# A change to a kernel

A Trainium2 kernel in raw Bass. Each change is traced through the code before it is run; then its result is given, and at the end why.

## The inputs

The reference program's inputs, by name, type and shape:

~~~text
x: float32 [16, 256, 128]
ctx_768: float32 [16, 64, 96]
L0_attn_Wq: float32 [128, 128]
L0_attn_bq: float32 [128]
L0_attn_Wk: float32 [128, 128]
L0_attn_bk: float32 [128]
L0_attn_Wv: float32 [128, 128]
L0_attn_bv: float32 [128]
L0_attn_Wo: float32 [128, 128]
L0_attn_bo: float32 [128]
L0_xattn_Wq: float32 [128, 128]
L0_xattn_bq: float32 [128]
L0_xattn_Wk: float32 [96, 128]
L0_xattn_bk: float32 [128]
L0_xattn_Wv: float32 [96, 128]
L0_xattn_bv: float32 [128]
L0_xattn_W1: float32 [128, 256]
L0_xattn_b1: float32 [256]
L0_xattn_W2: float32 [256, 128]
L0_xattn_b2: float32 [128]
L0_ffn_router_w: float32 [16, 128]
L0_ffn_gate_up_w: float32 [16, 128, 256]
L0_ffn_down_w: float32 [16, 128, 128]
L0_ffn_shared_gate_w: float32 [256, 128]
L0_ffn_shared_up_w: float32 [256, 128]
L0_ffn_shared_down_w: float32 [128, 256]
~~~

## The kernel

This version passes the check below. Parts that the changes do not touch are left out, as marked.

~~~python
import numpy as np
import concourse.bass as bass
from concourse import mybir
from contextlib import ExitStack
F32 = mybir.dt.float32
BF16 = mybir.dt.bfloat16
I32 = mybir.dt.int32
U32 = mybir.dt.uint32
ACT = mybir.ActivationFunctionType
ALU = mybir.AluOpType
AX = mybir.AxisListType
B, S, E = 16, 256, 128
M, EC = 64, 96
H, D = 16, 8
BLOCK, NGLOB = 64, 8
NB = S // BLOCK
PAIRS = H // 2
NT = B * S // 128
NE, TOPK, ED, SD = 16, 2, 128, 256
CAP = B * S + 128
# ... lines 21 to 27 stand in the diff
RUNS = [(GLOBALS[0], 1, 1, 0), (GLOBALS[1], GLOBALS[3] - GLOBALS[1], 4, 1), (GLOBALS[2], GLOBALS[4] - GLOBALS[2], 3, 5)]
G_ORDER = [a + s * i for a, s, c, _ in RUNS for i in range(c)]
assert sorted(G_ORDER) == GLOBALS
Q_PART = (0, 0, 0, 1, 1, 2)
K_PART = (0, 1, 2, 0, 1, 0)
NP = len(Q_PART)
# ... lines 34 to 36 left out
def constant_columns():
    p = np.arange(128)
    c = {}
    c["ident"] = np.eye(128)
# ... lines 41 to 51 left out
    c["experts"] = np.concatenate([np.tile(e, (128, 1)), np.tile(e * CAP, (128, 1)), p[:, None]], axis=1)
    c["ahead"] = np.concatenate([(p[:, None] < p[None, :]), np.ones((128, 128))], axis=1)
    return c
def shape_constants():
    p, t, k = np.arange(128)[:, None, None], np.arange(NT)[None, :, None], np.arange(TOPK)[None, None, :]
    row_of = ((t * 128 + p) * TOPK + k).reshape(128, NT * TOPK)
    return {"constants": np.concatenate(list(constant_columns().values()), axis=1).astype(np.float32),
            "row_of": np.concatenate([row_of, ROWS + 128 * np.arange(2 * NE)[None, :] + np.arange(128)[:, None]], axis=1).astype(np.int32)}
def at_least(eng, sem, value):
    if not isinstance(value, int) or value > 0:
        eng.wait_ge(sem, value)
def decoder(nc, t, out, phases="ABC"):
    ctx = ExitStack()
    with ctx:
        def sb(name, shape, dt=F32):
            return ctx.enter_context(nc.sbuf_tensor(name, shape, dt))
# ... lines 68 to 78 left out
        e_ = Sems("expert_")
        h_ = Sems("shared_")
        g_ = Sems("gather_")
        X = sb("x_rows", [128, NT, E])
        constants = sb("constants", list(t["constants"].shape))
        held, at = {}, 0
# ... lines 85 to 87 left out
        ident, same_head, outside, head_of_row = (held[n] for n in ("ident", "same_head", "outside", "head_of_row"))
# ... lines 89 to 106 left out
        wgu = sb("wgu", [E, NE, 2 * ED])
# ... lines 108 to 148 left out
        wd = kbd[0][:, :, :, :, :].rearrange("p j n a k -> p (j n a k)").bitcast(F32).rearrange("p (e c) -> p e c", c=E)
        zero_rows = sb("zero_rows", [128, 2 * NE - 1 + SLOT])
        row_of = sb("row_of", list(t["row_of"].shape), I32)
        st3, mv3 = sb("st3", [128, 2, 6]), sb("mv3", [128, 2, 2])
        veps3, rstd3 = sb("veps3", [128, 2]), sb("rstd3", [128, 2])
        xn3 = [sb(f"xn3_{i}", [128, 2, TOPK, SLOT]) for i in range(2)]
# ... lines 155 to 158 left out
        topf = sb("topf", [128, 2, TOPK])
        onehot = sb("onehot", [128, NT, TOPK, NE])
        topv = sb("topv", [128, NT, TOPK])
# ... lines 162 to 164 left out
        slots = sb("slots", [128, 2 * TOPK])
        picked = sb("picked", [128, 2, TOPK, NE])
        sloti = [sb(f"sloti{i}", [128, 2 * TOPK], I32) for i in range(2)]
        used = [sb(f"used{i}", [128, NE]) for i in range(2)]
        plan = sb("plan", [128, 6, NE])
        plani = sb("plani", [128, 2, NE], I32)
        tile_of = sb("tile_of", [128, 4])
        tails = sb("tails", [1, NE], I32)
# ... lines 173 to 194 stand in the diff
        ys = nc.dram_tensor("expert_out", (ROWS + 2 * NE * 128, E), F32, kind="Internal").ap()
        def loop2(eng, body, n):
            for k in (0, 1):
                body(k, 0, k)
            with eng.Fori(1, n // 2 - 1) as i:
                for k in (0, 1):
                    body(2 * i + k, i, k)
            for k in (0, 1):
# ... lines 203 to 226 stand in the diff
            with eng.Fori(alone // 2, B // 2 - 1) as i:
                body(2 * i, 0, True, True)
                body(2 * i + 1, 1, True, True)
            body(B - 2, 0, True, False)
            body(B - 1, 1, False, False)
        def numbers(eng, where, most):
            return nc.values_load_multi_w_load_instructions(where, engines=[eng.engine], min_val=0, max_val=most,
                                                            skip_runtime_bounds_check_because="the plan keeps them in range")[1]
        CROSS = "B" in phases
        def routed(b):
            return "C" in phases and (not isinstance(b, int) or 0 <= b < B)
        def wait_apart(eng, *waits):
            held = [(sem, v if isinstance(v, int) else eng.to_reg(v)) for sem, v in waits]
            eng.wait_ge(w_("began"), 1)
            for sem, v in held:
                at_least(eng, sem, v)
# ... lines 243 to 245 left out
        def _(sp):
            def load(dst, src, sem="weights", **how):
                sp.dma_start(dst, src, **how).then_inc(w_(sem), 16)
# ... lines 249 to 277 left out
            def regroup(s, b, p, keys):
                at = 0 if keys else S * p
                at_least(sp, s("pair"), 4 * (b - 1))
                for k in range(3):
                    sp.wait_ge(s("part"), 3 * b + k + 1)
                    for i in range(NP):
                        if Q_PART[i] == k:
                            sp.dma_start(qs[p][16 * i:16 * i + 16, :, :], part[:, k, at:at + S]).then_inc(s("got"), 16)
                        if keys and K_PART[i] == k:
                            sp.dma_start(kbd[p][16 * i:16 * i + 16].rearrange("r j n a k -> r j (n a k)"),
                                         part[:, k, S:3 * S]).then_inc(s("got"), 16)
                    if k == 0 and not keys:
                        sp.dma_start(ckbd[p][0:KROWS, :, :, :].rearrange("r j a k -> r j (a k)"),
                                     ck_scr[:, :, :, bass.ds(2 * M * b, 2 * M)].rearrange("i r j n -> (i r) j n")).then_inc(s("got"), 16)
                        at_least(sp, s("od"), b - 1)
                        sp.dma_start(cvbd[p][:, :, :], cvbd_all[:, bass.ds(b, 1), :, :].squeeze(1)).then_inc(s("got"), 16)
                wait_apart(sp, (s("got"), GOT[keys] * b + GOT[keys]))
            regroup(s_, 0, 0, True)
            sp.wait_ge(w_("ckpart"), 3)
            for i, k in enumerate(K_PART):
                sp.dma_start(ck_scr[i].rearrange("r j n -> (r j) n"), ckpart[:, k].rearrange("p b a k -> p (b a k)")).then_inc(w_("ck_put"), 16)
            sp.wait_ge(w_("ck_put"), 16 * NP)
            load(wgu[:, :, :], t["L0_ffn_gate_up_w"].rearrange("e c h -> c e h"), "experts")
            loop(sp, lambda b, p, one, two: one and regroup(s_, b + 1, 1 - p, True))
            if "B" in phases:
                sp.wait_ge(w_("cv"), 8)
                regroup(c_, 0, 0, False)
                sp.wait_ge(w_("set"), 5)
                for e in range(NE):
                    sp.dma_start(xs[NE * CAP + 128 * e:NE * CAP + 128 * (e + 1), :], zero_rows[:, NE + e:NE + e + SLOT]).then_inc(e_("zeros"), 16)
                sp.wait_ge(s_("pair"), 4 * B)
                load(wd, t["L0_ffn_down_w"].rearrange("e c h -> c e h"), "experts")
                loop(sp, lambda b, p, one, two: one and regroup(c_, b + 1, 1 - p, False))
            ov = out.rearrange("b (u p) c -> p (b u) c", p=128)
            if "C" not in phases:
                sp.wait_ge((c_ if "B" in phases else s_)("x_new"), B)
                sp.dma_start(ov, X[:, :, :]).then_inc(w_("stored"), 16)
                sp.wait_ge(w_("stored"), 16)
                return
            sp.wait_ge(r_("tails"), 1)
            with sp.Fori(0, NE // 4) as i:
                for q, end in enumerate(numbers(sp, tails[0:1, bass.ds(4 * i, 4)], NE * CAP - 128)):
                    sp.dma_start(xs[bass.ds(end, 128), :], zero_rows[:, bass.ds(4 * i + q, SLOT)]).then_inc(e_("zeros"), 16)
# ... lines 321 to 343 stand in the diff
        def _(pool):
            g = nc.gpsimd
            def rstd_of(s, b, mv=mv, veps=veps, rstd=rstd):
                wait_apart(pool, (s("aggr"), 2 * b + 2), (s("norm"), 2 * b))
                g.tensor_scalar(veps[:, :], mv[:, :, 1], EPS, None, ALU.add).then_inc(s("veps"), 1)
                pool.wait_ge(s("veps"), b + 1)
# ... lines 350 to 359 left out
            g.tensor_copy(identb[:, :], ident).then_inc(w_("ordered"), 1)
            g.memset(cvbd_all[:, :, :, :], 0.0).then_inc(w_("zeroed"), 1)
            g.memset(ck32, 0.0).then_inc(w_("zeroed"), 1)
            def add_bias(s, b, bias):
                pool.wait_ge(s("norm"), 2 * b + 2)
                g.tensor_tensor(X[:, bass.ds(2 * b, 2), :], X[:, bass.ds(2 * b, 2), :],
                                bias.unsqueeze(1).to_broadcast([128, 2, E]), ALU.add).then_inc(s("x_biased"), 1)
            def self_start(b, p):
                wait_apart(pool, (s_("xnT"), b + 1), (s_("vtok_ps"), b))
                for first, step, n, to in RUNS:
                    last = g.tensor_copy(xg[:, :, to:to + n],
                                         xnT[:, first:first + step * (n - 1) + 1:step].unsqueeze(1).to_broadcast([128, H, n]))
                last.then_inc(s_("xg"), 1)
                pool.wait_ge(s_("qk32"), 4 * b + 4)
                for dst, of in ((kg, k32), (qg, qkz)):
                    for first, step, n, to in RUNS:
                        src = of[p][:, first:first + step * (n - 1) + 1:step]
                        last = g.tensor_tensor(dst[p][:, :, to:to + n], src.unsqueeze(1).to_broadcast([128, H, n]),
                                               head_of_row[:, :].unsqueeze(2).to_broadcast([128, H, n]), ALU.mult)
                    last.then_inc(s_("kgqg"), 1)
            def self_body(b, p, one, two):
# ... lines 381 to 389 left out
                g.tensor_tensor(v, v, outside[:, :].unsqueeze(2).to_broadcast([128, NB, BLOCK]), ALU.mult).then_inc(s_("gmasked"), 1)
                wait_apart(pool, (s_("gq_rcp"), b + 1))
                g.tensor_scalar(pgq[:, :], pgq[:, :], gstat[:, 3:4], None, ALU.mult).then_inc(s_("gq_norm"), 1)
# ... lines 393 to 405 left out
            g.tensor_copy(zero_rows[:, E:E + 2 * NE].bitcast(I32), row_of[:, NT * TOPK:]).then_inc(w_("set"), 1)
# ... lines 407 to 413 left out
            if "B" in phases:
                def route_slots(b, p):
# ... lines 416 to 420 left out
                    for u in range(2):
                        g.tensor_tensor(picked[:, u, :, :], onehot[:, bass.ds(2 * b + u, 1), :, :].squeeze(1),
                                        rowpos[:, u, :].unsqueeze(1).to_broadcast([128, TOPK, NE]), ALU.mult).then_inc(r_("picked"), 1)
# ... lines 424 to 432 left out
                    g.tensor_copy(xn3[p][:, :, :, E:E + 1].rearrange("p u k o -> p (u k) o").bitcast(I32),
                                  row_of[:, bass.ds(4 * b, 4)].unsqueeze(2)).then_inc(r_("named"), 1)
                    g.tensor_copy(sloti[p][:, :], slots[:, :]).then_inc(r_("slot"), 1)
                def scatter(b, p):
                    wait_apart(pool, (r_("slot"), b + 1), (r_("named"), b + 1), (r_("twin"), b + 1), (r_("sent"), 64 * b))
                    for u in range(2):
                        for k in range(TOPK):
                            pool.indirect_dma_start(xs, bass.IndirectOffsetOnAxis(sloti[p][:, 2 * u + k:2 * u + k + 1], 0),
# ... lines 441 to 447 left out
                def cross_body(b, p, one, two):
                    add_bias(c_, b, rows[:, 1, :])
                    if two:
                        rstd_of(c_, b + 2)
                    route(b, p)
                loop(pool, cross_body, 4)
# ... lines 454 to 464 stand in the diff
            def context_biases():
                dve.wait_ge(w_("setup_ps"), 2)
                v.tensor_tensor(bo_[:, :], MISC[:, 0:E], rows[:, 0, :], ALU.add).then_inc(w_("bo_"), 1)
                v.tensor_tensor(cb1_[:, :], MISC[:, E:E + 2], cols[:, 6:8], ALU.add).then_inc(w_("bo_"), 1)
            def context_parts():
                dve.wait_ge(w_("ck32"), 4)
# ... lines 471 to 477 left out
            def stats(s, b, arrived, st=st, mv=mv):
                arrived(b)
                for u in range(2):
                    v.bn_stats(st[:, u, :], X[:, bass.ds(2 * b + u, 1), :].squeeze(1)).then_inc(s("stats"), 1)
# ... lines 482 to 484 left out
            def normalise(s, b):
                dve.wait_ge(s("rstd"), b + 1)
                at_least(dve, s("xT_ps"), b)
                for u in range(2):
                    v.tensor_scalar(xn[:, u, :], X[:, bass.ds(2 * b + u, 1), :].squeeze(1), mv[:, u, 0:1], rstd[:, u:u + 1],
                                    ALU.subtract, ALU.mult).then_inc(s("norm"), 1)
            def split_rest(s, b, p, n, at=0):
                r = res[:, 0:n]
                dve.wait_ge(s("part"), 3 * b + 1)
                v.tensor_tensor(r, qkz[p][:, 0:n], part[:, 0, at:at + n], ALU.subtract).then_inc(s("res"), 1)
                dve.wait_ge(s("res"), b + 1)
                v.tensor_copy(part[:, 1, at:at + n], r).then_inc(s("part"), 1)
                dve.wait_ge(s("part"), 3 * b + 2)
                v.tensor_tensor(part[:, 2, at:at + n], r, part[:, 1, at:at + n], ALU.subtract).then_inc(s("part"), 1)
            def row_max(s, b, u, half):
                use = 4 * b + 2 * u + half
                dve.wait_ge(s("scores"), use + 1)
                bank = P1[half]
                v.tensor_reduce(nmax[:, u, 8 * half:8 * half + 8], bank[:, :].rearrange("p (h k) -> p h k", k=64),
# ... lines 504 to 515 left out
            def attended(s, b):
# ... lines 517 to 519 left out
                v.tensor_tensor(attT[:, :], OD[:, 0:S], rden[:, :], ALU.mult).then_inc(s("attT"), 1)
# ... lines 521 to 525 left out
            def self_vg(b, p):
                dve.wait_ge(s_("vtok_ps"), b + 1)
                v.tensor_tensor(vg[p][:, :], A1[:, 2 * E:3 * E], same_head[:, :], ALU.mult).then_inc(s_("vg"), 1)
# ... lines 529 to 535 left out
            def self_body(b, p, one, two):
# ... lines 537 to 551 left out
                v.tensor_scalar(gstat[:, 1:2], gstat[:, 0:1], SCALE, None, ALU.mult).then_inc(s_("gq_bias"), 1)
# ... lines 553 to 569 left out
                elif CROSS:
                    dve.wait_ge(s_("xT_ps"), B)
# ... lines 572 to 574 left out
                v.tensor_tensor(gtmp[:, :, :], MISC[:, 0:128].rearrange("p (h g) -> p h g", g=NGLOB),
                                same_head[:, ::D].unsqueeze(2).to_broadcast([128, H, NGLOB]), ALU.mult).then_inc(s_("gtmp"), 1)
# ... lines 577 to 604 left out
            if "B" in phases:
                def cross_end(b):
                    dve.wait_ge(c_("y_ps"), b + 1)
# ... lines 608 to 611 left out
                def route_normalise(b, p):
# ... lines 613 to 616 left out
                    for u in range(2):
                        v.tensor_scalar(xn3[p][:, u, 0, 0:E], X[:, bass.ds(2 * b + u, 1), :].squeeze(1), mv3[:, u, 0:1],
                                        rstd3[:, u:u + 1], ALU.subtract, ALU.mult).then_inc(r_("norm"), 1)
                def route_pick(b):
# ... lines 621 to 628 left out
                    v.tensor_copy(topf[:, :, :], topi[:, :, 0:TOPK]).then_inc(r_("topf"), 1)
                    dve.wait_ge(r_("topf"), b + 1)
                    for u in range(2):
                        v.tensor_tensor(onehot[:, bass.ds(2 * b + u, 1), :, :].squeeze(1), number.unsqueeze(1).to_broadcast([128, TOPK, NE]),
                                        topf[:, u, :].unsqueeze(2).to_broadcast([128, TOPK, NE]), ALU.is_equal).then_inc(r_("onehot"), 1)
                    dve.wait_ge(r_("onehot"), 2 * b + 2)
                    oh = onehot[:, bass.ds(2 * b, 2), :, :]
# ... lines 636 to 643 left out
                def cross_body(b, p, one, two):
# ... lines 645 to 653 left out
                    if not isinstance(b, int) or b > 0:
# ... lines 655 to 667 left out
            if "C" in phases:
                def shared_gated(u, c, bank):
                    dve.wait_ge(h_("silu"), 2 * u + c + 1)
                    at_least(dve, h_("y_ps"), u)
                    v.tensor_tensor(shs[:, c, :], bank[:, :], sgs[:, c, :], ALU.mult).then_inc(h_("h"), 1)
                def shared_end(u, bank):
# ... lines 674 to 688 stand in the diff
                    step[0] += 1
                    ins.then_inc(r_("plan"), 1)
                    dve.wait_ge(r_("plan"), step[0])
                end = used[0]
                dve.wait_ge(r_("slot"), B)
                v.tensor_copy(tails[0:1, :], end[0:1, :]).then_inc(r_("tails"), 1)
# ... lines 695 to 699 left out
                then(v.tensor_tensor_scan(plan[:, CUM, :], plan[:, ONE, :], plan[:, TL, :], 0.0, ALU.mult, ALU.add))
                then(v.tensor_scalar(plan[:, MET, :], plan[:, CUM, :], experts[:, 2 * NE:2 * NE + 1], None, ALU.is_le))
                then(v.tensor_tensor(plan[:, AHEAD, :], plan[:, MET, :], plan[:, TL, :], ALU.mult))
                then(v.tensor_reduce(tile_of[:, 0:1], plan[:, MET, :], AX.X, ALU.add))
                then(v.tensor_reduce(tile_of[:, 1:2], plan[:, AHEAD, :], AX.X, ALU.add))
                then(v.tensor_tensor(tile_of[:, 2:3], experts[:, 2 * NE:2 * NE + 1], tile_of[:, 1:2], ALU.subtract))
                then(v.tensor_scalar(tile_of[:, 2:3], tile_of[:, 2:3], 128.0, None, ALU.mult))
# ... lines 707 to 738 stand in the diff
                    last.then_inc(g_("x_out"), 1)
                dve.wait_ge(h_("x"), B // 2)
                for b in range(B):
                    combine(b)
        @block.scalar
        def _(act):
            a_ = nc.scalar
            def context():
                act.wait_ge(w_("setup_ps"), 1)
                for i in range(2):
                    a_.copy(ctxT[:, 512 * i:512 * i + 512], PS[2 + i][0:EC, :]).then_inc(w_("ctxT"), 1)
                act.wait_ge(w_("zeroed"), 2)
                for i in range(2):
                    act.wait_ge(w_("setup_ps"), 2 + i + 1)
                    for a in range(2):
                        h = slice(64 * a, 64 * a + 64)
                        a_.activation(ck32[h, 8 * i:8 * i + 8, a, :], PS[4 + i][h, :].rearrange("p (b k) -> p b k", k=M), ACT.Identity,
                                      bias=cols[h, 4:5]).then_inc(w_("ck32"), 1)
                for i in range(4):
                    act.wait_ge(w_("setup_ps"), 4 + i + 1)
                    value_cells(a_, cvbd_all[:, 4 * i:4 * i + 4, :, :], PS[CV_BANKS[i]], w_("cv"))
                act.wait_ge(w_("setup_ps"), 9)
                a_.copy(rwT[:, :], PS[4][:, 0:NE]).then_inc(w_("turned"), 1)
                for i in range(2):
                    a_.copy(shT[:, 3 * i:3 * i + 3, :], PS[5 + i][:, 0:384].rearrange("p (i c) -> p i c", i=3)).then_inc(w_("turned"), 1)
            def self_start(b, p):
                act.wait_ge(s_("xT_ps"), b + 1)
                at_least(act, s_("vtok_ps"), b)
                a_.copy(xnT[:, :], A0[:, 0:S]).then_inc(s_("xnT"), 1)
            def first_part(s, b, p, n, made, got, at=0):
                act.wait_ge(s("qk32"), made)
                at_least(act, s("got"), got)
                a_.copy(part[:, 0, at:at + n], qkz[p][:, 0:n]).then_inc(s("part"), 1)
            def self_start2(b, p):
                act.wait_ge(s_("qk_ps"), 2 * b + 2)
                a_.activation(qkz[p][:, 0:S], A0[:, 0:S], ACT.Identity, bias=cols[:, 0:1]).then_inc(s_("qk32"), 1)
                kz = qkz[p][:, S:3 * S].rearrange("p (n a k) -> p n a k", a=2, k=BLOCK)
                for a in range(2):
                    h = slice(64 * a, 64 * a + 64)
                    a_.activation(kz[h, :, a, :], A0[h, S:2 * S].rearrange("p (n k) -> p n k", k=BLOCK), ACT.Identity,
                                  bias=cols[h, 1:2]).then_inc(s_("qk32"), 1)
                first_part(s_, b, p, 3 * S, 4 * b + 3, GOT[True] * b)
                a_.activation(k32[p][:, :], A0[:, S:2 * S], ACT.Identity, bias=cols[:, 1:2]).then_inc(s_("qk32"), 1)
            def self_start_values(b, p):
                act.wait_ge(s_("vdup_ps"), b + 1)
                value_cells(a_, vbd[p][:, :, :, :], A1, s_("vbd"))
            def self_start3(b, p):
                act.wait_ge(s_("vtok_ps"), b + 1)
                act.wait_ge(s_("vg"), b + 1)
                a_.copy(vtok[p][:, :, :], A1[:, 0:2 * E].rearrange("p (u c) -> p u c", u=2)).then_inc(s_("vtok"), 1)
# ... lines 789 to 795 left out
            def cross_start(b, p):
                act.wait_ge(c_("xT_ps"), b + 1)
                a_.copy(xnT[:, :], A0[:, 0:S]).then_inc(c_("xnT"), 1)
            def cross_start2(b, p):
                act.wait_ge(c_("q_ps"), b + 1)
                a_.activation(qkz[p][:, 0:S], A0[:, 0:S], ACT.Identity, bias=cols[:, 3:4]).then_inc(c_("qk32"), 1)
                if isinstance(b, int) and b == 0:
                    act.wait_ge(s_("got"), GOT[True] * B)
                first_part(c_, b, p, S, b + 1, GOT[False] * (b - 1), p * S)
            def cross_hidden(b):
                act.wait_ge(c_("h_ps"), b + 1)
                for i in range(2):
                    a_.activation(hT[:, i, :], MISC[:, i * S:(i + 1) * S], ACT.Relu, bias=cb1_[:, i:i + 1]).then_inc(c_("h"), 1)
            def self_body(b, p, one, two):
# ... lines 810 to 826 left out
                a_.activation(probs_g[:, :], P2[0][:, 0:S], ACT.Exp, scale=SCALE).then_inc(s_("gexp"), 1)
# ... lines 828 to 830 left out
                a_.copy(pgqT[:, :, :], MISC[:, 0:256].rearrange("p (u c) -> p u c", u=2)).then_inc(s_("pgqT"), 1)
# ... lines 832 to 838 left out
            if "B" in phases:
                def route_turn(b):
                    act.wait_ge(r_("xT_ps"), b + 1)
                    at_least(act, r_("logit_ps"), b)
                    a_.copy(x3s[:, :], A1[:, 0:S]).then_inc(r_("xnT"), 1)
                    a_.copy(x3T[:, bass.ds(S * b, S)], A1[:, 0:S]).then_inc(r_("xnT"), 1)
                def route_twin(b, p):
                    act.wait_ge(r_("norm"), 2 * b + 2)
                    a_.copy(xn3[p][:, :, 1, 0:E], xn3[p][:, :, 0, 0:E]).then_inc(r_("twin"), 1)
                def route_logits(b):
                    act.wait_ge(r_("logit_ps"), b + 1)
                    at_least(act, r_("topi"), 2 * b)
                    a_.copy(logits[:, :, :], MISC[:, 0:2 * NE].rearrange("p (u e) -> p u e", e=NE)).then_inc(r_("logits"), 1)
                def route_counts(b):
                    act.wait_ge(r_("count_ps"), b + 1)
                    at_least(act, r_("rowpos"), 2 * b)
                    a_.copy(counts[:, :, :], MISC[:, 0:3 * NE].rearrange("p (i e) -> p i e", e=NE)).then_inc(r_("counts"), 1)
                def cross_body(b, p, one, two):
# ... lines 857 to 860 left out
                    if not isinstance(b, int) or b > 0:
# ... lines 862 to 879 left out
            if "C" in phases:
                act.wait_ge(r_("both"), B)
                a_.activation(gate[:, :], topv[:, :, :].rearrange("p t k -> p (t k)"), ACT.Exp, scale=-1.0).then_inc(g_("gate_exp"), 1)
                def shared_silu(u, c, bank):
                    act.wait_ge(h_("gu_ps"), 2 * u + c + 1)
                    at_least(act, h_("h"), 2 * (u - 1) + c + 1)
                    a_.activation(sgs[:, c, :], bank[:, :], ACT.Silu).then_inc(h_("silu"), 1)
# ... lines 887 to 911 stand in the diff
            pe.wait_ge(w_("weights"), 16 * W_LOADS)
            def context():
                pe.wait_ge(w_("later"), 16 * W_LATER)
                for i in range(B * M // 128):
                    last = tr(PS[2 + i // 4][0:EC, (i % 4) * 128:(i % 4) * 128 + 128], ctx_rows[:, i, :], ident[:, :])
                last.then_inc(w_("setup_ps"), 1)
                mm(MISC[:, 0:E], cols[:, 2:3].to_broadcast([128, 128]), wo[:, :], start=True, stop=True)
                for i in range(2):
                    last = mm(MISC[:, E + i:E + i + 1], cw1[:, i * 128:(i + 1) * 128], cols[:, 5:6], start=True, stop=True)
# ... lines 921 to 923 left out
                for i in range(2):
                    mm(PS[4 + i][:, :], cwk[:, :], ctxT[:, 512 * i:512 * i + 512], start=True, stop=True).then_inc(w_("setup_ps"), 1)
                for i in range(4):
                    if CV_BANKS[i] == 7:
                        pe.wait_ge(w_("bo_"), 2)
                    for j in range(4):
                        bb = 4 * i + j
                        for a in range(2):
                            last = mm(PS[CV_BANKS[i]][64 * a:64 * a + 64, j * 128:(j + 1) * 128], ctxT[:, bb * M:(bb + 1) * M], cwv[:, :],
# ... lines 933 to 936 left out
                tr(PS[4][:, 0:NE], rw_rows[:, :], ident[0:NE, 0:NE])
                for i in range(6):
                    last = tr(PS[5 + i // 3][:, (i % 3) * 128:(i % 3) * 128 + 128], sh_rows[:, i, :], ident[:, :])
                last.then_inc(w_("setup_ps"), 1)
                pe.wait_ge(w_("turned"), 3)
# ... lines 942 to 944 left out
            def columns(s, b, free):
                pe.wait_ge(s("norm"), 2 * b + 2)
                at_least(pe, s("qk32"), free * b)
                for u in range(2):
                    last = tr(A0[:, u * 128:(u + 1) * 128], xn[:, u, :], ident[:, :])
                last.then_inc(s("xT_ps"), 1)
            def self_project(b, p):
                pe.wait_ge(s_("xnT"), b + 1)
                for i, w in enumerate((wq, wk)):
                    mm(A0[:, i * S:(i + 1) * S], w[:, :], xnT[:, :], start=True, stop=True).then_inc(s_("qk_ps"), 1)
# ... lines 955 to 992 left out
            def cross_project(b, p):
                pe.wait_ge(c_("xnT"), b + 1)
                mm(A0[:, 0:S], cwq[:, :], xnT[:, :], start=True, stop=True).then_inc(c_("q_ps"), 1)
            def self_body(b, p, one, two):
# ... lines 997 to 1001 left out
                pe.wait_ge(s_("got"), GOT[True] * b + GOT[True])
                for u in range(2):
                    for half in range(2):
                        if u == 0:
                            at_least(pe, s_("mT") if half else s_("nmax"), (3 * b if half else 4 * b))
                        else:
                            pe.wait_ge(s_("nmax"), 4 * b + half + 1)
# ... lines 1009 to 1026 left out
                mm(MISC[:, 0:S], qg[p][:, :, :].rearrange("p h g -> p (h g)"), k32[p][:, :], start=True, stop=True).then_inc(s_("gq_ps"), 1)
# ... lines 1028 to 1053 left out
                mm(P2[0][:, 0:S], shift_glob[SHIFT:128, :], qs[p][SHIFT:128, 0, :], start=False, stop=True).then_inc(s_("gk_ps"), 1)
# ... lines 1055 to 1060 left out
                mm(OD[:, S:2 * S], same_head[:, :], probs_g[:, :], start=False, stop=True, skip_group_check=True).then_inc(s_("od"), 1)
# ... lines 1062 to 1077 left out
            if "B" in phases:
# ... lines 1079 to 1083 left out
                def cross_out(b):
# ... lines 1085 to 1088 left out
                    last.then_inc(c_("y_ps"), 1)
                def route_turn(b, p):
# ... lines 1091 to 1094 left out
                    last.then_inc(r_("xT_ps"), 1)
# ... lines 1096 to 1100 left out
                def route_count(b):
# ... lines 1102 to 1106 left out
                    mm(MISC[:, 2 * NE:3 * NE], aheadb[:, 128:256], both[:, 1, :], start=False, stop=True).then_inc(r_("count_ps"), 1)
                def cross_body(b, p, one, two):
                    if one:
                        columns(c_, b + 1, 1)
                    pe.wait_ge(c_("got"), GOT[False] * b + GOT[False])
                    for u in range(2):
                        for half in range(2):
                            if u == 0:
                                at_least(pe, c_("mT") if half else c_("nmax"), (3 * b if half else 4 * b))
                            else:
                                pe.wait_ge(c_("nmax"), 4 * b + half + 1)
# ... lines 1118 to 1127 left out
                    if not isinstance(b, int) or b > 0:
# ... lines 1129 to 1132 left out
                    def pair(i):
                        pe.wait_ge(c_("mT"), 3 * b + (2 if i < 2 else 3))
                        for jj, j in enumerate(STEP_PAIRS[i]):
                            last = mm(P2[i % 2][:, jj * S:(jj + 1) * S], ckbd[p][:, j, :, :].rearrange("p a k -> p (a k)"), qs[p][:, j, :],
# ... lines 1137 to 1166 left out
                        at_least(pe, r_("counts"), b)
                        route_logits(b)
                        route_count(b)
            if "C" in phases:
                def shared_in(u, c, banks):
                    at_least(pe, h_("h"), 2 * u + c - (0 if banks is SHARED_IN else 1))
# ... lines 1173 to 1233 stand in the diff
        src = bank[64 * a:64 * a + 64, :].rearrange("p (ng jj a d) -> p ng jj a d", jj=2, a=2, d=D)[:, :, :, a, :]
        full = dst[64 * a:64 * a + 64].rearrange("p n (g jj) c -> p (n g) (jj c)", jj=2)
        for jj in range(2):
            cell = jj * 48 + a * D
            last = eng.copy(full[:, :, cell:cell + D], src[:, :, jj, :])
        last.then_inc(sem, 1)
# ... lines 1240 to 1257 left out
~~~

## The check

Each version is built for the chip and then run in the instruction-level simulator with its race detector on. The run must end, and the outputs must be finite and agree with the reference within bounds. A version can fail by a data race, a semaphore race, a deadlock, NaN or inf, wrong values, a read of memory that it has not written, or a refusal by the build. The simulator fills memory that was never written with NaN and refuses most reads of bytes that still belong to an earlier tile.

## Change 1, to the kernel above

~~~diff
--- before.py
+++ after.py
@@ -21,7 +21,7 @@
 TILES = B * S * TOPK // 128 + NE
 ROWS = B * S * TOPK
 SLOT = E + 16
-RING = 8
+RING, BACK = 16, 8
 EPS = 1e-5
 SCALE = 1.0 / float(np.sqrt(D))
 GLOBALS = [int(g) for g in np.linspace(0, S - 1, NGLOB)]
@@ -173,22 +173,21 @@
         tile_row = sb("tile_row", [1, 2, 128], I32)
         gate = sb("gate", [128, NT * TOPK])
         xt = [sb(f"xt{i}", [128, SLOT]) for i in range(RING)]
-        xtT = [sb(f"xtT{i}", [E, 128]) for i in range(2)]
-        sg = [sb(f"sg{i}", [128, ED]) for i in range(2)]
-        eh = [sb(f"eh{i}", [128, ED]) for i in range(2)]
-        ehT = [sb(f"ehT{i}", [ED, 128]) for i in range(2)]
-        ey = [sb(f"ey{i}", [128, E]) for i in range(4)]
+        turned = [sb(f"turned{i}", [128, 2 * 2 * 128]) for i in range(2)]
+        sg = [sb(f"sg{i}", [128, 2, ED]) for i in range(2)]
+        eh = [sb(f"eh{i}", [128, 2, ED]) for i in range(2)]
+        ey = [sb(f"ey{i}", [128, 2, E]) for i in range(4)]
         sgs = probs[:, 0:4, :].rearrange("p (c i) n -> p c (i n)", c=2)
         shs = probs[:, 4:8, :].rearrange("p (c i) n -> p c (i n)", c=2)
         ring_space = [qs[0][:, :, :].rearrange("p j q -> p (j q)"), qs[1][:, :, :].rearrange("p j q -> p (j q)"),
                       kbd[1][:, :, :, :, :].rearrange("p j n a k -> p (j n a k)")]
         yrow = [ring_space[min(i // 2, 2)][:, 1024 * (i - 2 * min(i // 2, 2)):1024 * (i - 2 * min(i // 2, 2)) + 1024].bitcast(F32)
-                .rearrange("p (k c) -> p k c", c=E) for i in range(RING)]
+                .rearrange("p (k c) -> p k c", c=E) for i in range(BACK)]
         CV_BANKS = (2, 3, 6, 7)
         PS = [ctx.enter_context(nc.psum_tensor(f"ps{i}", [128, 512], F32)) for i in range(8)]
         A0, A1, MISC = PS[0], PS[1], PS[7]
         P1, P2, OD = PS[2:4], PS[4:6], PS[6]
-        XT, GU, HT, YT = PS[0], PS[1:3], PS[3], PS[4]
+        TT, GU, YT = PS[0:2], PS[2:4], PS[4]
         SHARED_IN, SHARED_OUT = PS[5:7], PS[7]
         ck_scr = nc.dram_tensor("ck_scr", (NP, 2 * D, PAIRS, 2 * B * M), BF16, kind="Internal").ap()
         xs = nc.dram_tensor("expert_in", (NE * CAP + NE * 128, SLOT), F32, kind="Internal").ap()
@@ -203,24 +202,32 @@
                 body(n - 2 + k, n // 2 - 1, k)
         EARLY = 2
         MIXED = B // 2 - EARLY
-        def skewed(eng, stages, n, mixed=None):
-            most = max(lag for _, lag in stages)
-            def at(k, i, q):
-                for f, lag in stages:
-                    if not isinstance(k, int) or 0 <= k - lag < n:
-                        f(k - lag, i - (lag + RING - 1 - q) // RING, (q - lag) % RING)
-            for k in range(RING):
-                at(k, 0, k)
-            with eng.Fori(1, MIXED + 1) as i:
-                for q in range(RING):
+        TURNS = RING // 2
+        STEPS = TILES // 2
+        MIXES = MIXED // 2
+        def step_loop(eng, step, most, before=None, mixed=None):
+            if before:
+                before(0)
+            for s in range(TURNS):
+                step(s, 0, s)
+            with eng.Fori(1, MIXES + 1) as i:
+                if before:
+                    before(i)
+                for q in range(TURNS):
+                    step(TURNS * i + q, i, q)
                     if mixed:
-                        mixed(i + EARLY - 1, q)
-                    at(RING * i + q, i, q)
-            with eng.Fori(MIXED + 1, n // RING) as i:
-                for q in range(RING):
-                    at(RING * i + q, i, q)
-            for k in range(n, n + most):
-                at(k, k // RING, k % RING)
+                        mixed(2 * i + EARLY - 2 + q // 4, q % 4)
+            with eng.Fori(MIXES + 1, STEPS // TURNS) as i:
+                if before:
+                    before(i)
+                for q in range(TURNS):
+                    step(TURNS * i + q, i, q)
+            if most and before:
+                before(STEPS // TURNS)
+            for s in range(STEPS, STEPS + most):
+                step(s, s // TURNS, s % TURNS)
+        def due(m):
+            return not isinstance(m, int) or 0 <= m < STEPS
         def loop(eng, body, alone=2):
             for b in range(alone):
                 body(b, b % 2, True, True)
@@ -321,23 +328,27 @@
             sp.wait_ge(e_("zeros"), 16 * 2 * NE)
             sp.wait_ge(r_("sent"), 64 * B)
             sp.wait_ge(e_("tile_row"), 1)
-            def tile_in(k, i, p):
-                wait_apart(sp, (e_("xT_ps"), k - 3), (e_(f"out{p % 4}"), 16 * (2 * i + p // 4 - 1) if not isinstance(i, int) or i > 0 else 0))
-                first = sp.value_load(tile_row[0:1, 0, bass.ds(k, 1)], min_val=0, max_val=NE * CAP + 128 * (NE - 1))
-                sp.dma_start(xt[p][:, :], xs[bass.ds(first, 128), :]).then_inc(e_(f"in{p % 4}"), 16)
-            skewed(sp, [(tile_in, 0)], TILES)
+            first = []
+            def load_first(i):
+                first[:] = numbers(sp, tile_row[0:1, 0, bass.ds(RING * i, RING)], NE * CAP + 128 * (NE - 1))
+            def tiles_in(s, i, q):
+                wait_apart(sp, (e_("tt_ps"), s - 3 if not isinstance(s, int) or s > 3 else 0),
+                           *(((e_(f"out{q % 4}"), 32 * (2 * i + q // 4 - 1)),) if not isinstance(i, int) or i > 0 else ()))
+                for p in (2 * q, 2 * q + 1):
+                    sp.dma_start(xt[p][:, :], xs[bass.ds(first[p], 128), :]).then_inc(e_(f"in{q % 4}"), 16)
+            step_loop(sp, tiles_in, 0, load_first)
             def rows_back(b):
-                got, base = (g_(f"got{b % 4}"), 0) if b % RING < 4 else (e_(f"in{b % 4}"), 16 * (TILES // 4))
-                sp.dma_start(yrow[b % RING][:, :, :].rearrange("p (u k) c -> p u (k c)", k=TOPK),
+                got, base = (g_(f"got{b % 4}"), 0) if b % BACK < 4 else (e_(f"in{b % 4}"), 16 * (TILES // 4))
+                sp.dma_start(yrow[b % BACK][:, :, :].rearrange("p (u k) c -> p u (k c)", k=TOPK),
                              ys[512 * b:512 * (b + 1), :].rearrange("(u p k) c -> p u (k c)", p=128, k=TOPK)).then_inc(got, 16)
             for q in range(4):
                 sp.wait_ge(e_(f"out{q}"), 16 * (TILES // 4))
-            for b in range(RING):
+            for b in range(BACK):
                 rows_back(b)
             for b in range(B):
                 sp.wait_ge(g_("x_out"), b + 1)
-                if b + RING < B:
-                    rows_back(b + RING)
+                if b + BACK < B:
+                    rows_back(b + BACK)
                 sp.dma_start(ov[:, 2 * b:2 * b + 2, :], X[:, 2 * b:2 * b + 2, :]).then_inc(w_("stored"), 16)
             sp.wait_ge(w_("stored"), 16 * B)
         @block.gpsimd
@@ -454,11 +465,13 @@
                 route(B, 0)
                 route(B + 1, 1)
             if "C" in phases:
-                def rows_out(k, i, p):
-                    wait_apart(pool, (e_("y"), k + 1))
-                    pool.indirect_dma_start(ys, bass.IndirectOffsetOnAxis(xt[p][:, E:E + 1].bitcast(I32), 0),
-                                            ey[p % 4][:, :], None).then_inc(e_(f"out{p % 4}"), 16)
-                skewed(pool, [(rows_out, 0)], TILES)
+                def rows_out(s, i, q):
+                    wait_apart(pool, (e_("y"), s + 1))
+                    for j in range(2):
+                        p = 2 * q + j
+                        pool.indirect_dma_start(ys, bass.IndirectOffsetOnAxis(xt[p][:, E:E + 1].bitcast(I32), 0),
+                                                ey[q % 4][:, j, :], None).then_inc(e_(f"out{q % 4}"), 16)
+                step_loop(pool, rows_out, 0)
         @block.vector
         def _(dve):
             v = nc.vector
@@ -674,15 +687,11 @@
                     dve.wait_ge(h_("y_ps"), u + 1)
                     xu = X[:, bass.ds(4 * u, 4), :]
                     v.tensor_tensor(xu, bank[:, :].rearrange("p (t c) -> p t c", t=4), xu, ALU.add).then_inc(h_("x"), 1)
-                def shared(u):
-                    for c in range(2):
-                        shared_gated(u, c, (SHARED_IN[1], GU[1])[c])
-                    shared_end(u, (SHARED_OUT, HT)[u])
                 def mixed(u, q):
-                    if q in (1, 4):
-                        shared_gated(u, q // 4, SHARED_IN[1])
-                    if q == 7:
-                        shared_end(u, SHARED_OUT)
+                    if q == 0:
+                        shared_end(u - 1, SHARED_OUT)
+                    if q in (1, 2):
+                        shared_gated(u, q - 1, SHARED_IN[1])
                 COUNT, TL, CUM, MET, AHEAD, ONE = range(6)
                 step = [0]
                 def then(ins):
@@ -707,32 +716,40 @@
                 then(v.scalar_tensor_tensor(tile_of[:, 2:3], tile_of[:, 0:1], float(CAP), tile_of[:, 2:3], ALU.mult, ALU.add))
                 then(v.tensor_scalar(tile_of[:, 2:3], tile_of[:, 2:3], float(NE * CAP + 128 * (NE - 1)), None, ALU.min))
                 v.tensor_scalar(tile_of[:, 3:4], tile_of[:, 0:1], float(NE - 1), None, ALU.min).then_inc(e_("tile_of"), 1)
-                shared(0)
+                shared_gated(0, 0, SHARED_IN[1])
+                shared_gated(0, 1, GU[1])
+                shared_end(0, YT)
                 dve.wait_ge(e_("map_ps"), 1)
-                v.tensor_copy(tile_row[0:1, :, :], XT[0:1, 0:256].rearrange("p (i k) -> p i k", i=2)).then_inc(e_("tile_row"), 1)
-                shared(1)
+                v.tensor_copy(tile_row[0:1, :, :], TT[0][0:1, 0:256].rearrange("p (i k) -> p i k", i=2)).then_inc(e_("tile_row"), 1)
+                shared_gated(1, 0, SHARED_IN[1])
+                shared_gated(1, 1, GU[1])
                 dve.wait_ge(g_("gate_exp"), 1)
                 then(v.tensor_scalar(gate[:, :], gate[:, :], 1.0, None, ALU.add))
                 then(v.reciprocal(gate[:, :], gate[:, :]))
-                def tile(k, i, p):
-                    dve.wait_ge(e_("silu"), k + 1)
-                    at_least(dve, e_("hT_ps"), k - 1)
-                    p = p % 2
-                    v.tensor_tensor(eh[p][:, :], GU[p][:, ED:2 * ED], sg[p][:, :], ALU.mult).then_inc(e_("h"), 1)
-                def tile_end(k, i, p):
-                    dve.wait_ge(e_("y_ps"), k + 1)
-                    at_least(dve, e_(f"out{p % 4}"), 16 * (2 * i + p // 4))
-                    v.tensor_copy(ey[p % 4][:, :], YT[:, 0:E]).then_inc(e_("y"), 1)
-                skewed(dve, [(tile, 0), (tile_end, 2)], TILES, mixed)
+                def gated(m, p):
+                    dve.wait_ge(e_("silu"), m + 1)
+                    at_least(dve, e_("tt_ps"), m + 2)
+                    up = GU[p][:, :].rearrange("p (j h) -> p j h", j=2)[:, :, ED:2 * ED]
+                    v.tensor_tensor(eh[p][:, :, :], up, sg[p][:, :, :], ALU.mult).then_inc(e_("h"), 1)
+                def evict(m, q):
+                    dve.wait_ge(e_("y_ps"), m + 1)
+                    v.tensor_copy(ey[q % 4][:, :, :], YT[:, 0:2 * E].rearrange("p (j c) -> p j c", j=2)).then_inc(e_("y"), 1)
+                def step(s, i, q):
+                    if due(s - 1):
+                        gated(s - 1, (q + 1) % 2)
+                    if due(s - 4):
+                        evict(s - 4, q)
+                step_loop(dve, step, 4, None, mixed)
+                shared_end(B // 2 - 1, SHARED_OUT)
                 def combine(b):
-                    got, base = (g_(f"got{b % 4}"), 0) if b % RING < 4 else (e_(f"in{b % 4}"), 16 * (TILES // 4))
-                    dve.wait_ge(got, base + 16 * (b // RING + 1))
+                    got, base = (g_(f"got{b % 4}"), 0) if b % BACK < 4 else (e_(f"in{b % 4}"), 16 * (TILES // 4))
+                    dve.wait_ge(got, base + 16 * (b // BACK + 1))
                     for u in range(2):
                         xu = X[:, 2 * b + u:2 * b + u + 1, :].squeeze(1)
                         for k in range(TOPK):
                             if k:
                                 dve.wait_ge(g_("first"), 2 * b + u + 1)
-                            last = v.scalar_tensor_tensor(xu, yrow[b % RING][:, 2 * u + k, :], gate[:, 4 * b + 2 * u + k:4 * b + 2 * u + k + 1], xu,
+                            last = v.scalar_tensor_tensor(xu, yrow[b % BACK][:, 2 * u + k, :], gate[:, 4 * b + 2 * u + k:4 * b + 2 * u + k + 1], xu,
                                                           ALU.mult, ALU.add)
                             if k == 0:
                                 last.then_inc(g_("first"), 1)
@@ -887,25 +904,26 @@
                 for u in range(EARLY):
                     for c in range(2):
                         shared_silu(u, c, (SHARED_IN[0], GU[0])[c])
+                def copy(s, p):
+                    act.wait_ge(e_("tt_ps"), s + 1)
+                    at_least(act, e_("gu_ps"), s - 1)
+                    at_least(act, e_("y_ps"), s - 4)
+                    a, z = 0 if due(s) else 256, 512 if due(s - 3) else 256
+                    a_.copy(turned[p][:, a:z], TT[p][:, a:z]).then_inc(e_("turned"), 1)
+                def silu(m, p):
+                    act.wait_ge(e_("gu_ps"), m + 1)
+                    at_least(act, e_("h"), m - 1)
+                    gates = GU[p][:, :].rearrange("p (j h) -> p j h", j=2)[:, :, 0:ED]
+                    a_.activation(sg[p][:, :, :], gates, ACT.Silu).then_inc(e_("silu"), 1)
+                def step(s, i, q):
+                    if due(s) or due(s - 3):
+                        copy(s, q % 2)
+                    if due(s - 1):
+                        silu(s - 1, (q + 1) % 2)
                 def mixed(u, q):
-                    if q in (1, 4):
-                        shared_silu(u, q // 4, SHARED_IN[0])
-                def turn(k, i, p):
-                    act.wait_ge(e_("xT_ps"), k + 1)
-                    at_least(act, e_("gu_ps"), k - 1)
-                    p = p % 2
-                    a_.copy(xtT[p][:, :], XT[:, 0:128]).then_inc(e_("xtT"), 1)
-                def silu(k, i, p):
-                    act.wait_ge(e_("gu_ps"), k + 1)
-                    at_least(act, e_("h"), k - 1)
-                    p = p % 2
-                    a_.activation(sg[p][:, :], GU[p][:, 0:ED], ACT.Silu).then_inc(e_("silu"), 1)
-                def turn_h(k, i, p):
-                    act.wait_ge(e_("hT_ps"), k + 1)
-                    at_least(act, e_("y_ps"), k - 1)
-                    p = p % 2
-                    a_.copy(ehT[p][:, :], HT[:, 0:128]).then_inc(e_("ehT"), 1)
-                skewed(act, [(turn, 0), (silu, 1), (turn_h, 2)], TILES, mixed)
+                    if q in (0, 1):
+                        shared_silu(u, q, SHARED_IN[0])
+                step_loop(act, step, 3, None, mixed)
         @block.tensor
         def _(pe):
             mm, tr = nc.tensor.matmul, nc.tensor.transpose
@@ -1173,61 +1191,75 @@
                     for k in range(2):
                         last = mm(banks[k][:, :], shT[:, 2 * k + c, :], x3T[:, bass.ds(512 * u, 512)], start=True, stop=True)
                     last.then_inc(h_("gu_ps"), 1)
-                def shared_out(u, half, bank):
-                    if half == 0:
-                        pe.wait_ge(h_("h"), 2 * u + 2)
-                        at_least(pe, h_("x"), u)
-                    for j in (2 * half, 2 * half + 1):
+                def shared_out(u, bank):
+                    pe.wait_ge(h_("h"), 2 * u + 2)
+                    at_least(pe, h_("x"), u)
+                    for j in range(4):
                         for c in range(2):
                             last = mm(bank[:, j * E:(j + 1) * E], shs[:, c, j * 128:(j + 1) * 128], shT[:, 4 + c, :], start=(c == 0), stop=(c == 1))
-                    if half == 1:
-                        last.then_inc(h_("y_ps"), 1)
+                    last.then_inc(h_("y_ps"), 1)
                 def shared(u):
                     shared_in(u, 0, SHARED_IN)
                     shared_in(u, 1, GU)
-                    for half in range(2):
-                        shared_out(u, half, (SHARED_OUT, HT)[u])
+                    shared_out(u, (YT, SHARED_OUT)[u])
                 def mixed(u, q):
-                    if q in (0, 3):
-                        shared_in(u, q // 3, SHARED_IN)
-                    if q in (6, 7):
-                        shared_out(u, q - 6, SHARED_OUT)
+                    if q in (0, 1):
+                        shared_in(u, q, SHARED_IN)
+                    if q == 3:
+                        shared_out(u, SHARED_OUT)
                 pe.wait_ge(r_("xnT"), 2 * B)
                 pe.wait_ge(c_("x_new"), B)
                 pe.wait_ge(r_("counts"), B)
                 shared(0)
                 pe.wait_ge(e_("tile_of"), 1)
                 for i in range(2):
-                    last = tr(XT[0:1, i * 128:(i + 1) * 128], tile_of[:, 2 + i:3 + i], ident[:, :])
+                    last = tr(TT[0][0:1, i * 128:(i + 1) * 128], tile_of[:, 2 + i:3 + i], ident[:, :])
                 last.then_inc(e_("map_ps"), 1)
                 shared(1)
-                pe.wait_ge(h_("x"), EARLY)
+                pe.wait_ge(h_("x"), 1)
+                pe.wait_ge(h_("h"), 4)
                 pe.wait_ge(e_("tile_row"), 1)
                 pe.wait_ge(w_("experts"), 32)
-                def expert_of(k):
-                    return pe.value_load(tile_row[0:1, 1, bass.ds(k, 1)], min_val=0, max_val=NE - 1)
-                def turn(k, i, p):
-                    pe.wait_ge(e_(f"in{p % 4}"), 16 * (2 * i + p // 4 + 1))
-                    at_least(pe, e_("xtT"), k)
-                    tr(XT[:, 0:128], xt[p][:, 0:E], ident[:, :]).then_inc(e_("xT_ps"), 1)
-                def gate_up(k, i, p):
-                    which = expert_of(k)
-                    p = p % 2
-                    pe.wait_ge(e_("xtT"), k + 1)
-                    at_least(pe, e_("h"), k - 1)
-                    mm(GU[p][:, 0:2 * ED], xtT[p][:, :], wgu[:, bass.ds(which, 1), :].squeeze(1), start=True, stop=True).then_inc(e_("gu_ps"), 1)
-                def turn_h(k, i, p):
-                    p = p % 2
-                    pe.wait_ge(e_("h"), k + 1)
-                    at_least(pe, e_("ehT"), k)
-                    tr(HT[:, 0:128], eh[p][:, :], ident[:, :]).then_inc(e_("hT_ps"), 1)
-                def down(k, i, p):
-                    which = expert_of(k)
-                    p = p % 2
-                    pe.wait_ge(e_("ehT"), k + 1)
-                    at_least(pe, e_("y"), k)
-                    mm(YT[:, 0:E], ehT[p][:, :], wd[:, bass.ds(which, 1), :].squeeze(1), start=True, stop=True).then_inc(e_("y_ps"), 1)
-                skewed(pe, [(turn, 0), (gate_up, 1), (turn_h, 2), (down, 3)], TILES, mixed)
+                expert = {}
+                def load_experts(i):
+                    where = i if isinstance(i, int) else 1
+                    tiles = range(-8 if where else 0, RING - 2 if where < STEPS // TURNS else 0)
+                    held = numbers(pe, tile_row[0:1, 1, bass.ds(RING * i + tiles[0], len(tiles))], NE - 1)
+                    expert.clear()
+                    expert.update(zip(tiles, held))
+                def turns(s, i, q):
+                    at_least(pe, e_("turned"), s - 1)
+                    if due(s):
+                        pe.wait_ge(e_(f"in{q % 4}"), 32 * (2 * i + q // 4 + 1))
+                        for j in range(2):
+                            last = tr(TT[q % 2][:, 128 * j:128 * j + 128], xt[2 * q + j][:, 0:E], ident[:, :])
+                    if due(s - 3):
+                        pe.wait_ge(e_("h"), s - 2)
+                        for j in range(2):
+                            last = tr(TT[q % 2][:, 256 + 128 * j:384 + 128 * j], eh[(q + 1) % 2][:, j, :], ident[:, :])
+                    last.then_inc(e_("tt_ps"), 1)
+                def gate_up(m, p, tile):
+                    pe.wait_ge(e_("turned"), m + 1)
+                    at_least(pe, e_("h"), m - 1)
+                    for j in range(2):
+                        last = mm(GU[p][:, 2 * ED * j:2 * ED * j + 2 * ED], turned[p][:, 128 * j:128 * j + 128],
+                                  wgu[:, bass.ds(expert[tile + j], 1), :].squeeze(1), start=True, stop=True)
+                    last.then_inc(e_("gu_ps"), 1)
+                def down(m, p, tile):
+                    pe.wait_ge(e_("turned"), m + 4)
+                    at_least(pe, e_("y"), m)
+                    for j in range(2):
+                        last = mm(YT[:, E * j:E * j + E], turned[p][:, 256 + 128 * j:384 + 128 * j],
+                                  wd[:, bass.ds(expert[tile + j], 1), :].squeeze(1), start=True, stop=True)
+                    last.then_inc(e_("y_ps"), 1)
+                def step(s, i, q):
+                    if due(s) or due(s - 3):
+                        turns(s, i, q)
+                    if due(s - 1):
+                        gate_up(s - 1, (q + 1) % 2, 2 * q - 2)
+                    if due(s - 4):
+                        down(s - 4, (q + 1) % 2, 2 * q - 8)
+                step_loop(pe, step, 4, load_experts, mixed)
 W_LOADS, W_LATER = 6, 19
 def value_cells(eng, dst, bank, sem):
     for a in range(2):
~~~

### Trace

1. The diff, hunk by hunk.
 - Constants: `RING, BACK = 16, 8`.
 - SBUF: 16 `xt`; `turned` replaces `xtT` and `ehT`; `sg`, `eh` and `ey` double in width.
 - PSUM: `TT`=PS0,1, `GU`=PS2,3, `YT`=PS4.
 - Driver: `step_loop` replaces `skewed`, with two tiles per step.
 - SP: `tiles_in` loads tile pairs, with `tt_ps` and `out` waits; `rows_back` uses BACK.
 - Pool: `rows_out` scatters pairs.
 - DVE: `mixed`, the early shared blocks, `gated` and `evict`; the `out` wait of `tile_end` is gone.
 - ACT: `copy`, `silu`, `mixed`.
 - PE: `shared_out`, `mixed`, `load_experts`, `turns`, `gate_up`, `down`.

2. Loop counts. TILES = 64+16 = 80, STEPS = 40, TURNS = 8, MIXED = 6, MIXES = 3. Static steps are 0..7, the mixed loop gives 8..31, the plain loop 32..39, and the tail 40..43 (PE, DVE) or 40..42 (ACT). `mixed(2 * i + EARLY - 2 + q // 4, q % 4)` gives u = 2,3 / 4,5 / 6,7, so all eight shared blocks are covered with 0 and 1.

3. Are the experts indexed correctly? At i=0 the keys are 0..13. In the loops they are -8..13, and at i=5 they are -8..-1, loaded from columns 72..79. `2 * q - 2` plus j runs from -2 to 13, and `2 * q - 8` starts at -8. At s=40, `gate_up(39)` uses keys -2,-1 (tiles 78, 79) and `down(36)` uses -8,-7 (72, 73). All keys exist. Up to 22 values are live on PE; the register limit is not on the printed lines.

4. TT and `turned`. `turns(s)` waits `turned` ≥ s-1, so copy s-2 has left TT[s%2]. Copy s waits `gu_ps` ≥ s-1 (`gate_up(s-2)` done) and `y_ps` ≥ s-4 (`down(s-5)` done). Those are the two last readers of that `turned` buffer's halves. `gate_up(m)` takes copy m from turned[m%2]; `down(m)` waits m+4 and takes copy m+3 from turned[(m+1)%2], which matches `(q + 1) % 2` at s=m+4. For s<3 only columns 0:256 are copied, and `down` starts after copy 3, so no unwritten half is read.

5. `eh`, `sg` and GU. `gated(m)` waits `tt_ps` ≥ m+2, so `turns(m+1)`, the reader of eh[m%2] from m-2, is done. At m=39 the value is 41 and `turns(40)` supplies it. `silu(m)` and `gate_up(m)` wait `h` ≥ m-1, which frees sg and the GU bank. DVE reads GU only after `silu`, so ACT and DVE do not meet in that bank. A GU pair is 512 fp32, which is the 2 KiB bank; the Trainium skill's PSUM page says a second start clears bits over the bank and not data, and each group here is a single matmul. These are sound.

6. Does the shared interleave deadlock? At u=2, PE `shared_in(2,1)` after step 9 needs `h` ≥ 5, from DVE `shared_gated(2,0)` after its step 9. That needs `silu` 5 (ACT, after step 8) and `y_ps` 2 from the early block. DVE step 9 needs `tt_ps` 10 and `y_ps` 6, both from PE step 9, already issued. `shared_out(2)` needs `h` 6 and `x` 2, supplied after DVE steps 10 and 8. No cycle appears. u=7 ends with the added `shared_end(B // 2 - 1, SHARED_OUT)`, so `h_("x")` reaches 8. Before the steps, PE waits `x` 1 (YT free), `h` 4 (GU free) and `tile_row` (TT[0] free).

7. Can an `in` wait be met by mixed increments? Steps s and s+4 share a semaphore. `tiles_in(s+4)` waits `tt_ps` ≥ s+1, after PE has passed its wait for step s; s=4 waits 1. Only one pair is outstanding per semaphore, and the wait asks for both transfers in full. The final value is 10 steps × 32 = 320 = 16·20, agreeing with `16 * (TILES // 4)`.

8. xt and the `out` semaphore. `tiles_in(s)` waits 32·(2i+q//4-1). At s=8 that is 32, which is step 0's scatter, so the index column in xt[0], xt[1] is free. Could step 4's scatter fill that count? It needs `evict(4)`, hence `down(4)`, which PE issues after `turns(8)` waited for the very load SP issues after this wait. It cannot.

9. `ey` reuse. `evict(m)` writes ey[m%4], which scatter m-4 reads. The new body waits only `dve.wait_ge(e_("y_ps"), m + 1)`; the old line `at_least(dve, e_(f"out{p % 4}"), ...)` went. Is there an indirect order? At m=4, `down(4)` is in PE step 8, after `turns(8)` has waited `in0` ≥ 96 (32·(2+0+1)). SP issued that load after `out0` ≥ 32, so scatter 0 is complete. A middle trip, m=20: PE step 24 waits for load 24, issued after scatter 16. The last covered is m=35: `turns(39)` waits `in3`, and load 39 waited `out3` ≥ 256, covering scatter 31.

10. The tail, m=36. `down(36)` is in PE step 40, where `due(40)` is false, so `turns(40)` skips the `in` wait and waits only `turned` 39 and `h` 38. No load 40 exists. The last `out0` wait behind any load PE consumed is that of load 36: 32·(8+1-1) = 256, which covers steps 0..28. Scatter 32 needs 288. So `evict(36)` overwrites ey[0] with nothing requiring scatter 32 to have finished reading it. The same holds for `evict(37..39)` against scatters 33..35.

11. Does something else close it? Pool `rows_out` waits only `y`; it orders the scatter after `evict(32)`, and DVE waits on nothing from Pool. SP's `wait_ge(e_(f"out{q}"), 320)` comes later and feeds `rows_back`, not `evict`. DVE's steps 40..43 run `gated` and `evict` alone, with no `before` hook. The DMA page of the Trainium skill names the completion semaphore as the order an author has for a transfer; DVE neither waits on it nor on anything that followed it. The four-step distance is only timing.

12. Remaining places. `rows_back` and `combine` keep a ring of eight through BACK. SBUF grows by about 15 KB per partition (8·1088 for xt plus 6144 for the rest); the total cannot be formed from the printed lines. The new operands give each DVE operation at most one PSUM input.

13. Weighing. The steady pipeline, the shared interleave and the semaphores hold. The deleted `out` wait is replaced by the load chain only while loads continue; for steps 36..39 it is missing on every schedule. A DVE write and a scatter's read of `ey` are unordered, which a race detector should report as a data race. If only actual overlap were caught, the four-step slack might hide it.

Verdict before the run: it fails with a data race (chance of passing: 17 in 100).

### Result

The version failed with a data race.

~~~text
RaceCondition: Single-core race (core 0)
WRITE(ey0) without proper synchronization with prior op READ(ey0) that updates expert_out0 to 272, but this WRITE only waited on expert_out0 >= 256. The prior op is SDMA packets on SWDGE queue 0 (qPoolDynamic) engines 0,1,2,3,4,5,6,7,8,9,10,11,12,13,14,15 (#128 on engine 0).
Prior Instruction I-1882 :  PL DMACopy out=[dt.float32@expert_out_set:[[128, 12288], [1, 128]]] in=[dt.float32@ey0_set:[[256, 128], [1, 128]], dt.int32@xt0_set+128:[[144, 128], [1, 1]], R[Pool_last_index_1880]] queue=qPoolDynamic mode=Copy oob_is_err=True cce_op=AluOpType.bypass single_packet=False ant_dge_precooked=False  update:S[expert_out0]+=16
Current Instruction I-3553 : DVE TensorCopy wait:S[expert_y_ps]>=37 out=[dt.float32@ey0_set:[[256, 128], [1, 256]]] in=[dt.float32@ps4_set:[[512, 128], [1, 256]]]  update:S[expert_y]++1
~~~

## Trying a fix

Step 10 found it: `evict(36)` waits `expert_y_ps` 37 and inherits `expert_out0` 256, while step 32's scatters raise it to 272 and 288. `evict` must wait itself. A second tail slip: `copy(42)` wants `gu_ps` 41, but 40 `gate_up` calls exist, so it needs a cap.

~~~diff
--- before.py
+++ after.py
@@ -732,6 +732,7 @@
                     up = GU[p][:, :].rearrange("p (j h) -> p j h", j=2)[:, :, ED:2 * ED]
                     v.tensor_tensor(eh[p][:, :, :], up, sg[p][:, :, :], ALU.mult).then_inc(e_("h"), 1)
-                def evict(m, q):
+                def evict(m, i, q):
                     dve.wait_ge(e_("y_ps"), m + 1)
+                    at_least(dve, e_(f"out{q % 4}"), 32 * (2 * i + q // 4 - 1))
                     v.tensor_copy(ey[q % 4][:, :, :], YT[:, 0:2 * E].rearrange("p (j c) -> p j c", j=2)).then_inc(e_("y"), 1)
                 def step(s, i, q):
@@ -739,5 +740,5 @@
                         gated(s - 1, (q + 1) % 2)
                     if due(s - 4):
-                        evict(s - 4, q)
+                        evict(s - 4, i, q)
                 step_loop(dve, step, 4, None, mixed)
                 shared_end(B // 2 - 1, SHARED_OUT)
@@ -907,5 +908,5 @@
                 def copy(s, p):
                     act.wait_ge(e_("tt_ps"), s + 1)
-                    at_least(act, e_("gu_ps"), s - 1)
+                    at_least(act, e_("gu_ps"), min(s - 1, STEPS) if isinstance(s, int) else s - 1)
                     at_least(act, e_("y_ps"), s - 4)
                     a, z = 0 if due(s) else 256, 512 if due(s - 3) else 256
~~~

With `m = s - 4`, the new count is 32·(m // 4), both transfers of every scatter through m-4; at m=36 it is 288. Scatter m waits for `evict(m)`, so its uncounted increments follow the wait, and no cycle arises. The cap lets `copy(42)` run after `gate_up(39)`; it writes only columns 256:512. The remaining risk is another fault late in the tail or in the combine phase that the race hid, which the recounted totals make unlikely. Chance of passing: 87 in 100.

The patched version passed the check.

The run confirms that the two waits together pass; neither was tested alone, and the patched version was not run on a chip. The patch cures the fault. Up to m=35 the new wait repeats order that the load chain already gave, so it gives up no overlap there; in the drain it adds the missing order. The cap only removes an impossible count. The whole change is kept, and the printed lines show no other place to mend.

## Why change 1 failed

The deciding rule comes from the code and the message: a write to `ey` must be ordered after the scatter that reads its old contents, by a wait of its own or through a chain of waits. Before the change, `at_least(dve, e_(f"out{p % 4}"), ...)` in `tile_end` held that order in the drain too.

The second rule, from the code: a wait may not ask for more than its semaphore ever receives. The old `turn` ran only for real tiles, so its `gu_ps` wait stayed within the total; `copy` also runs in the drain. No run showed that hang.

A chip is exposed too: the Trainium skill's DMA page gives the completion semaphore as the ordering an author has, so a late scatter could send rows of step 36 to step 32's places (not run).

The trace in hindsight. Steps 9 and 10 decided it: the load chain covers `ey` until m=35 and no further. The message settles step 11's question of another closing order.

Step 4 is false at the end: "Copy s waits `gu_ps` ≥ s-1 (`gate_up(s-2)` done)". At copy 42 no such call exists. ACT would stop there, and PE's `down(39)`, waiting for `turned` 43, would hang (not run). So step 13's "the semaphores hold" is false.

Step 12: "8·1088" should be 8·576, as SLOT is 144; growth is 4608+6144 = 10752 bytes, not "about 15 KB".

Step 11: "DVE waits on nothing from Pool" overlooks `dve.wait_ge(r_("slot"), B)`, which is earlier and orders no scatter of `rows_out`.

To carry over. When a buffer-reuse wait is removed because waits in other stages imply it, such as the wait before a later load, trace the pipeline's drain steps again, where some of those stages no longer run. There, also compare each wait's value with the total increments its semaphore ever gets.
